# A change to a kernel

A Trainium2 kernel in Tile for eight cores. Each change is traced through the code before it is run; then its result is given, and at the end why.

## The inputs

From the reference program:

~~~python
kernel_name = 'mk_hybrid_d1_jaxref_r8_85569f'
~~~

The reference program's inputs, by name, type and shape, before any split over the cores:

~~~text
L0_attn_a_hidden_states: bfloat16 [2, 1024, 512]
L0_attn_a_Wq: bfloat16 [512, 512]
L0_attn_a_Wc: bfloat16 [512, 64]
L0_attn_a_Wk: bfloat16 [64, 512]
L0_attn_a_Wv: bfloat16 [64, 512]
L0_attn_a_Wo: bfloat16 [512, 512]
L0_attn_b_w_attn: bfloat16 [512, 1536]
L0_attn_b_b_attn: bfloat16 [1536]
L0_attn_b_w_proj: bfloat16 [512, 512]
L0_attn_b_b_proj: bfloat16 [512]
L0_ffn_lora_A: bfloat16 [8, 16, 512]
L0_ffn_lora_B: bfloat16 [8, 512, 16]
L0_ffn_W: bfloat16 [512, 512]
L0_ffn_bias: bfloat16 [512]
L0_ffn_lora_weights: bfloat16 [8]
~~~

## The kernel

This version passes the check below.

~~~python
import math
import ml_dtypes
import numpy as np
import concourse.bass as bass
import concourse.tile as tile
from concourse import mybir
from concourse.libnrt import PhysicalAddress, get_dma_mask_from_physical, logical_to_physical_core_id
BF = mybir.dt.bfloat16
F32 = mybir.dt.float32
HF = mybir.dt.float16
ALU = mybir.AluOpType
ACTF = mybir.ActivationFunctionType
POOL = mybir.EngineType.Pool
NODE = 128
EPS = 1e-5
CHUNKS = [(0, 4), (4, 2), (6, 2)]
SHIFT_A = 60.0
SHIFT_B = 50.0
RATE = 1.0
AHEAD = 4
LAG = 2
def input_shard_spec():
    return {}
def _phys(lg, par):
    return logical_to_physical_core_id(lg, par, trn_type="TRN2")
def _engines(ps, dsts, per):
    taken, out = 0, []
    for pd in dsts:
        free = get_dma_mask_from_physical(ps, pd) & ~taken
        mine = [e for e in range(16) if free >> e & 1][:per]
        assert len(mine) == per, (ps, pd, hex(free))
        m = sum(1 << e for e in mine)
        taken |= m
        out.append(m)
    return out
def _bf(a):
    return np.asarray(a, np.float32).astype(ml_dtypes.bfloat16)
def _tables():
    pos = np.arange(1024, dtype=np.float32)
    inv = (1.0 / np.float32(10000.0) ** (np.arange(0, 16, 2, dtype=np.float32) / np.float32(16))).astype(np.float32)
    fr = inv[:, None] * pos[None, :]
    cos16 = np.cos(np.concatenate([fr, fr], 0)).astype(np.float32)
    sin16 = np.sin(np.concatenate([fr, fr], 0)).astype(np.float32)
    sin16[:8] *= -1.0
    cos = np.tile(cos16, (8, 1))
    sin = np.tile(sin16, (8, 1))
    base = np.float32(2 ** (-2 ** (-(math.log2(32) - 3))))
    slopes = (base ** np.arange(1, 33, dtype=np.float32)).astype(np.float32)
    s16 = slopes * np.float32(16)
    s1 = _bf(s16).astype(np.float32)
    s2 = _bf(s16 - s1).astype(np.float32)
    ph, pl = np.floor(pos / 32) * 32, pos % 32
    qrow = np.stack([np.ones_like(pos)] * 3 + [ph, pl, ph, pl, np.zeros_like(pos)])
    krow = np.zeros((4, 8, 8, 1024), np.float32)
    for g in range(4):
        for i in range(8):
            h = 8 * g + i
            t = (s1[h].astype(np.float64) + s2[h].astype(np.float64)) * pos
            for j in range(3):
                krow[g, j, i] = _bf(t).astype(np.float32)
                t = t - krow[g, j, i]
            krow[g, 3:5, i] = -s1[h]
            krow[g, 5:7, i] = -s2[h]
    hm = np.zeros((128, 8), np.float32)
    for h in range(8):
        hm[16 * h:16 * h + 16, h] = 1.0
    return cos.astype(np.float16), sin.astype(np.float16), _bf(qrow), _bf(krow), _bf(np.eye(128)), hm
class Kern:
    def __init__(self, tc, ins, outs):
        self.tc, self.nc, self.ins, self.out = tc, tc.nc, ins, outs[0]
        self.i = {k.replace("L0_", ""): v for k, v in ins.items()}
    def sb(self, shape, dt, name):
        return self.pool.tile(shape, dt, name=name)
    def ms(self, shape, dt):
        return self.psum.tile(shape, dt, name="ms", tag="ms", bufs=2)
    def load(self):
        nc, I = self.nc, self.i
        cos, sin, qrow, krow, ident, hm = _tables()
        t = {n: nc.inline_tensor(a, name="tb_" + n) for n, a in
             dict(cos=cos, sin=sin, qrow=qrow, krow=krow, ident=ident, hm=hm).items()}
        sb = self.sb
        S, A = nc.sync, nc.scalar
        self.xt = sb([128, 8, 512], BF, "xt")
        self.id_t = sb([128, 128], BF, "ident")
        self.hm = sb([128, 8], F32, "hm")
        self.wq = sb([128, 4, 128], BF, "wq")
        self.wqr = sb([128, 4, 8, 2, 8], BF, "wqr")
        self.wc = sb([128, 4, 128], BF, "wc")
        self.wk = sb([128, 128], BF, "wk")
        self.wkr = sb([128, 8, 2, 8], BF, "wkr")
        self.wv = sb([128, 128], BF, "wv")
        self.cos = sb([128, 1024], HF, "cos")
        self.sin = sb([128, 1024], HF, "sin")
        self.ident = self.id_t[:]
        for w in (self.wc, self.wk, self.wv):
            nc.vector.memset(w[:], 0.0)
        for grp in range(2):
            lo = 64 * (1 - grp)
            nc.gpsimd.memset(self.qb[lo:lo + 64, grp, :], 0.0)
            nc.gpsimd.memset(self.kzb[lo:lo + 64, 4 * grp:4 * grp + 4, :].rearrange("p a c -> p (a c)"), 0.0)
        A.dma_start(out=self.id_t[:], in_=t["ident"][:, :])
        A.dma_start(out=self.wc[:, :, 0:64], in_=I["attn_a_Wc"][:, :].rearrange("(k p) c -> p k c", p=128))
        A.dma_start(out=self.cos[:], in_=t["cos"][:, :])
        A.dma_start(out=self.sin[:], in_=t["sin"][:, :])
        A.dma_start(out=self.hm[:], in_=t["hm"][:, :])
        pid = S.partition_id()
        g, b = pid % 4, pid // 4
        xr = I["attn_a_hidden_states"][:, :, :].rearrange("b (t p) d -> p (b t) d", p=128)
        cols = bass.ds(g * 128, 128)
        for i in range(2):
            S.dma_start(out=self.xt[:, 2 * i:2 * i + 2, :], in_=xr[:, bass.ds(b * 8 + 2 * i, 2), :])
        S.dma_start(out=self.wk[0:64, :], in_=I["attn_a_Wk"][:, cols])
        S.dma_start(out=self.wq[:], in_=I["attn_a_Wq"][:, cols].rearrange("(k p) c -> p k c", p=128))
        S.dma_start(out=self.wv[0:64, :], in_=I["attn_a_Wv"][:, cols])
        for i in range(2, 4):
            S.dma_start(out=self.xt[:, 2 * i:2 * i + 2, :], in_=xr[:, bass.ds(b * 8 + 2 * i, 2), :])
        self.xo = sb([128, 2, 512], BF, "xo")
        self.wo = sb([128, 4, 512], BF, "wo")
        self.wp = sb([128, 4, 512], BF, "wp")
        self.w = sb([128, 4, 512], BF, "w")
        self.la = sb([128, 512], BF, "la")
        self.lb = sb([128, 4, 8, 16], BF, "lb")
        self.lw = sb([128, 1], BF, "lw")
        self.br = sb([128, 2, 512], BF, "br")
        self.wat = sb([128, 4, 3, 128], BF, "wat")
        self.bqk = sb([128, 2], BF, "bqk")
        self.bv = sb([128, 128], BF, "bv")
        S.dma_start(out=self.w[:], in_=I["ffn_W"][:, :].rearrange("(o p) d -> p o d", p=128))
        S.dma_start(out=self.la[:], in_=I["ffn_lora_A"][:, :, :].rearrange("n r d -> (n r) d"))
        for o in range(4):
            S.dma_start(out=self.lb[:, o], in_=I["ffn_lora_B"][:, 128 * o:128 * o + 128, :].rearrange("n p r -> p n r"))
        for n in range(8):
            S.dma_start(out=self.lw[16 * n:16 * n + 16, :],
                        in_=I["ffn_lora_weights"][n:n + 1].rearrange("(a b) -> a b", b=1).broadcast_to([16, 1]))
        for s in range(2):
            S.dma_start(out=self.xo[:, s:s + 1, :], in_=xr[:, bass.ds(b * 8 + 4 * s + g, 1), :])
        S.dma_start(out=self.wo[:], in_=I["attn_a_Wo"][:, :].rearrange("(k p) c -> p k c", p=128))
        S.dma_start(out=self.br[:, 0, :], in_=I["ffn_bias"][:].rearrange("(a d) -> a d", a=1).broadcast_to([128, 512]))
        S.dma_start(out=self.br[:, 1, :], in_=I["attn_b_b_proj"][:].rearrange("(a d) -> a d", a=1).broadcast_to([128, 512]))
        war = I["attn_b_w_attn"][:, :].rearrange("(k p) (s c) -> p k s c", p=128, s=3)
        for s in (1, 0, 2):
            S.dma_start(out=self.wat[:, :, s, :], in_=war[:, :, s, cols])
        ba = I["attn_b_b_attn"][:].rearrange("(s c o) -> s c o", s=3, o=1)
        for s in range(2):
            S.dma_start(out=self.bqk[:, s:s + 1], in_=ba[s, cols, :])
        S.dma_start(out=self.bv[:], in_=I["attn_b_b_attn"][:].rearrange("(s a c) -> s a c", s=3, a=1)[2, :, cols].broadcast_to([128, 128]))
        for grp in range(2):
            lo = 64 * (1 - grp)
            S.dma_start(out=self.qb[lo:lo + 8, grp, :], in_=t["qrow"][:, :])
            S.dma_start(out=self.kzb[lo:lo + 8, 4 * grp:4 * grp + 4, :],
                        in_=t["krow"][bass.ds(g, 1), :, 4 * grp:4 * grp + 4, :].rearrange("o p a c -> (o p) a c"))
        S.dma_start(out=self.wp[:], in_=I["attn_b_w_proj"][:, :].rearrange("(k p) c -> p k c", p=128))
    def clear(self):
        G = self.nc.gpsimd
        G.memset(self.va[:].rearrange("p a b c -> p (a b) c")[:, :, 16:17], 1.0)
        G.memset(self.vb[:].rearrange("p a b c -> p (a b) c")[:, :, 16:17], 1.0)
        for f in self.fin:
            G.memset(f[:].rearrange("p a b c -> p (a b c)"), 0.0)
    def transpose_out(self, xn, dst, eng, dt=BF):
        nc = self.nc
        ps = self.ms([128, 4, 128], dt)
        ident = self.ident if dt == BF else self.ident_h[:]
        for k in range(4):
            nc.tensor.transpose(ps[:, k, :], xn[:, 128 * k:128 * k + 128], ident)
        if eng == "act":
            nc.scalar.copy(out=dst, in_=ps[:])
        else:
            nc.vector.tensor_copy(out=dst, in_=ps[:])
    def ln_pre(self, h):
        nc = self.nc
        st = self.wk_pool.tile([128, 4, 6], F32, name="st", tag="st")
        mv = self.wk_pool.tile([128, 4, 2], F32, name="mv", tag="mv")
        rs = self.wk_pool.tile([128, 4], F32, name="rs", tag="rs")
        for half in range(2):
            for j in (2 * half, 2 * half + 1):
                nc.vector.bn_stats(out=st[:, j, :], in_=self.xt[:, 4 * h + j, :])
                nc.vector.bn_aggr(out=mv[:, j, :], in_=st[:, j, :])
            sl = slice(2 * half, 2 * half + 2)
            if h == 0:
                nc.scalar.activation(out=rs[:, sl], in_=mv[:, sl, 1], func=ACTF.Ln, bias=self.eps[:])
                nc.scalar.activation(out=rs[:, sl], in_=rs[:, sl], func=ACTF.Exp, scale=-0.5)
            else:
                nc.vector.tensor_scalar(out=rs[:, sl], in0=mv[:, sl, 1], scalar1=EPS, scalar2=None, op0=ALU.add)
                nc.gpsimd.tensor_tensor(out=rs[:, sl], in0=rs[:, sl], in1=self.mhalf[:].broadcast_to([128, 2]), op=ALU.pow)
        yield 2
        for j in range(4):
            xn = self.wk_pool.tile([128, 512], HF, name="xn", tag="xn")
            nc.vector.tensor_scalar(out=xn[:], in0=self.xt[:, 4 * h + j, :], scalar1=mv[:, j, 0:1], scalar2=rs[:, j:j + 1],
                                    op0=ALU.subtract, op1=ALU.mult)
            t = 4 * h + j
            self.transpose_out(xn, self.lnT[:, :, 128 * t:128 * t + 128], "act" if h == 0 else "dve", HF)
            yield 1
    def evac(self, out, in_, h):
        if h == 0:
            self.nc.scalar.copy(out=out, in_=in_)
        else:
            self.nc.vector.tensor_copy(out=out, in_=in_)
    def lat(self, h):
        nc = self.nc
        ps = self.ms([128, 512], F32)
        for k in range(4):
            nc.tensor.matmul(ps[:], lhsT=self.wc[:, k, :], rhs=self.lnT[:, k, 512 * h:512 * h + 512], start=k == 0, stop=k == 3)
            if k < 3:
                yield 0
        self.evac(self.latT[:, 512 * h:512 * h + 512], ps[:], h)
        yield 2
    def rope(self, get, dst, h):
        nc = self.nc
        sl = slice(512 * h, 512 * h + 512)
        t = []
        for v, tab in enumerate((self.cos, self.sin)):
            ps = self.ms([128, 512], F32)
            for _ in get(v, ps):
                yield 0
            x = self.wk_pool.tile([128, 512], F32, name=f"t{v}", tag=f"t{v}")
            nc.vector.tensor_tensor(out=x[:], in0=ps[:], in1=tab[:, sl], op=ALU.mult)
            t.append(x)
            yield 1
        nc.vector.tensor_tensor(out=dst, in0=t[0][:], in1=t[1][:], op=ALU.add)
    def q_a(self, h):
        nc = self.nc
        def get(v, ps):
            for k in range(4):
                w = self.wq[:, k, :] if v == 0 else self.wqr[:, k].rearrange("p a b c -> p (a b c)")
                nc.tensor.matmul(ps[:], lhsT=w, rhs=self.lnT[:, k, 512 * h:512 * h + 512], start=k == 0, stop=k == 3)
                if k < 3:
                    yield
        yield from self.rope(get, self.qa[:, 512 * h:512 * h + 512], h)
    def k_a(self, h):
        nc = self.nc
        def get(v, ps):
            w = self.wk[:] if v == 0 else self.wkr[:].rearrange("p a b c -> p (a b c)")
            nc.tensor.matmul(ps[:], lhsT=w, rhs=self.latT[:, 512 * h:512 * h + 512], start=True, stop=True)
            return ()
        kc = self.wk_pool.tile([128, 512], HF, name="kc", tag="kc", bufs=2)
        yield from self.rope(get, kc[:], h)
        self.kc_a[h] = kc
    def kz_a(self, h, hs):
        for i in hs:
            self.nc.vector.tensor_scalar(out=self.kza[:, i, 512 * h:512 * h + 512], in0=self.kc_a[h][:], scalar1=self.hm[:, i:i + 1],
                                         scalar2=None, op0=ALU.mult)
    def v_a(self, h):
        nc = self.nc
        ps = self.ms([128, 4, 128], F32)
        for j in range(4):
            t = 4 * h + j
            nc.tensor.matmul(ps[:, j, :], lhsT=self.latT[:, 128 * t:128 * t + 128], rhs=self.wv[:], start=True, stop=True)
        self.evac(self.va[:, 4 * h:4 * h + 4, :, 0:16], ps[:].rearrange("p t (h d) -> p t h d", h=8), h)
        yield 1
    def prep_early(self):
        nc = self.nc
        self.ident_h = self.sb([128, 128], HF, "identh")
        nc.scalar.copy(out=self.ident_h[:], in_=self.ident)
        for half in range(2):
            nc.gpsimd.tensor_copy(out=self.wkr[:, :, half, :],
                                  in_=self.wk[:].rearrange("p (h s d) -> p h s d", h=8, s=2)[:, :, 1 - half, :])
        for half in range(2):
            nc.gpsimd.tensor_copy(out=self.wqr[:, :, :, half, :],
                                  in_=self.wq[:].rearrange("p k (h s d) -> p k h s d", h=8, s=2)[:, :, :, 1 - half, :])
    def prep_lora(self):
        nc = self.nc
        self.lbT = self.sb([128, 512], BF, "lbT")
        self.weff = self.sb([128, 4, 512], BF, "weff")
        lw32 = self.sb([128, 1], F32, "lw32")
        nc.vector.tensor_scalar(out=lw32[:], in0=self.lw[:], scalar1=2.0, scalar2=None, op0=ALU.mult)
        ps = self.ms([128, 512], BF)
        for o in range(4):
            nc.tensor.transpose(ps[:, 128 * o:128 * o + 128], self.lb[:, o].rearrange("p n r -> p (n r)"), self.ident)
        nc.vector.tensor_scalar(out=self.lbT[:], in0=ps[:], scalar1=lw32[:], scalar2=None, op0=ALU.mult)
        self.bqk32 = self.sb([128, 2], F32, "bqk32")
        nc.vector.tensor_copy(out=self.bqk32[:], in_=self.bqk[:])
        yield 1
        for d in range(4):
            ps = self.ms([128, 512], F32)
            nc.tensor.matmul(ps[:], lhsT=self.la[:, 128 * d:128 * d + 128], rhs=self.lbT[:], start=True, stop=False, skip_group_check=True)
            yield 0
            for o in range(4):
                nc.tensor.matmul(ps[:, 128 * o:128 * o + 128], lhsT=self.w[:, o, 128 * d:128 * d + 128], rhs=self.ident,
                                 start=False, stop=o == 3, skip_group_check=True)
            nc.vector.tensor_copy(out=self.weff[:, d, :], in_=ps[:])
            yield 1
    def sc(self):
        return self.psum.tile([128, 2, 512], F32, name="sc", tag="sc", bufs=2)
    def units(self, ph):
        us = []
        for c, (t0, nt) in enumerate(CHUNKS):
            nh = 4 // nt
            nhg = 8 // nh
            last = 7 if ph == "a" else t0 + nt - 1
            order = [(hg, kt) for hg in range(nhg) for kt in range(last + 1)]
            if ph == "a" and c == 0:
                order = [(hg, kt) for half in range(2) for hg in range(nhg) for kt in range(4 * half, 4 * half + 4)]
            for hg, kt in order:
                us.append(dict(ph=ph, c=c, t0=t0, nt=nt, nh=nh, hg=hg, hs=range(hg * nh, hg * nh + nh), kt=kt,
                               qs=t0 if ph == "a" else max(t0, kt),
                               bank=(ph, c, hg // 4), off=68 * (hg % 4), first=kt == 0 and hg % 4 == 0, last=kt == last,
                               end=kt == last and hg == nhg - 1, begin=kt == 0 and hg == 0))
        return us
    def S(self, u):
        nc = self.nc
        sc = u["sc"] = self.psum.tile([128, 512], F32, name="sc", tag="sc", bufs=4)
        n = 128 * (u["t0"] + u["nt"] - u["qs"])
        u["n"], u["W"] = n, 128 * u["nt"]
        for i, h in enumerate(u["hs"]):
            o = sc[:, i * u["W"]:i * u["W"] + n]
            kt = slice(128 * u["kt"], 128 * u["kt"] + 128)
            q = slice(128 * u["qs"], 128 * u["qs"] + n)
            kz, qq = (self.kza, self.qa[:, q]) if u["ph"] == "a" else (self.kzb, self.qb[:, h // 4, q])
            nc.tensor.matmul(o, lhsT=kz[:, h, kt], rhs=qq, start=True, stop=True, skip_group_check=True)
    def E(self, u):
        nc = self.nc
        n, W, nh = u["n"], u["W"], u["nh"]
        p = u["p"] = self.wk_pool.tile([128, 512], BF, name="pt", tag="pt", bufs=8)
        src = u["sc"][:].rearrange("p (h w) -> p h w", w=W)[:, :, 0:n]
        dst = p[:].rearrange("p (h w) -> p h w", w=W)[:, :, 0:n]
        if u["ph"] == "a":
            nc.scalar.activation(out=dst, in_=src, func=ACTF.Exp, scale=0.25, bias=-SHIFT_A)
        else:
            nc.scalar.activation(out=dst, in_=src, func=ACTF.Exp, scale=1.0 / 16.0, bias=-SHIFT_B)
            if u["kt"] >= u["t0"]:
                d = dst[:, :, 0:128]
                nc.gpsimd.affine_select(out=d, in_=d, pattern=[[0, nh], [1, 128]], compare_op=ALU.is_ge, fill=self.zero,
                                        base=0, channel_multiplier=-1)
    def PV(self, u):
        nc = self.nc
        first = u["first"]
        if first:
            self.pvs[u["bank"]] = self.psum.tile([128, 512], F32, name="pv", tag="pv", bufs=2)
        pv = self.pvs[u["bank"]]
        v = self.va if u["ph"] == "a" else self.vb
        d = u["qs"] - u["t0"]
        for i, h in enumerate(u["hs"]):
            for j in range(d, u["nt"]):
                idx = u["off"] + 17 * (j * u["nh"] + i)
                nc.tensor.matmul(pv[:, idx:idx + 17],
                                 lhsT=u["p"][:, i * u["W"] + 128 * (j - d):i * u["W"] + 128 * (j - d) + 128],
                                 rhs=v[:, u["kt"], h, :], start=first, stop=u["last"], skip_group_check=True)
                first = False
        if u["last"]:
            self.norm(u)
        if u["end"]:
            self.att_out(u["ph"], u["c"])
    def norm(self, u):
        nc = self.nc
        nt, nh = u["nt"], u["nh"]
        c0 = (64 if u["ph"] == "b" else 0) + 8 * u["t0"] + u["hg"] * 4
        rc = self.rc[:, c0:c0 + 4]
        pv = self.pvs[u["bank"]][:, u["off"]:u["off"] + 68].rearrange("p (x e) -> p x e", e=17)
        nc.vector.reciprocal(out=rc, in_=pv[:, :, 16])
        dst = self.at[u["ph"]][:, u["t0"]:u["t0"] + nt, u["hg"] * nh:u["hg"] * nh + nh, :]
        nc.vector.tensor_tensor(out=dst, in0=pv[:, :, 0:16].rearrange("p (j h) d -> p j h d", h=nh),
                                in1=rc.rearrange("p (j h o) -> p j h o", h=nh, o=1).broadcast_to([128, nt, nh, 16]), op=ALU.mult)
    def att_out(self, ph, c):
        nc = self.nc
        t0, nt = CHUNKS[c]
        ps = self.ms([128, 4, 128], BF)
        for j in range(nt):
            nc.tensor.transpose(ps[:, j, :], self.at[ph][:, t0 + j].rearrange("p h d -> p (h d)"), self.ident)
        nc.vector.tensor_copy(out=self.atT[ph][:, t0:t0 + nt, :], in_=ps[:, 0:nt, :])
        self.send_tiles(ph, c)
    def arms(self):
        for arm in self.tc.SwitchCoreId([POOL], n=4 * NODE):
            r = arm.logical % 8
            base = (arm.logical - r) % NODE
            par = arm.node_id_4 & 1
            yield arm, r, [_phys(base + j, par) for j in range(8)]
    def tr(self, src, dst, pd, m, sem):
        pa = PhysicalAddress.from_phys(pd)
        return bass.RemoteDMATransfer(dma_engine_mask=m, src=src, dst=bass.Dst(dst, rid=pa.rid, pnc=pa.pnc, write_sem=sem.sem))
    def send_tiles(self, ph, c):
        t0, nt = CHUNKS[c]
        sem, recv = self.sem[ph][c], self.a2[ph][c]
        for arm, r, ps in self.arms():
            own = [ps[r // 4 * 4 + j] for j in range(4)]
            ms = _engines(arm.pa.phys, own, 4)
            self.cc.remote_dma_fused([self.tr(self.atT[ph][:, t0 + (j - t0) % nt, :], recv[:, r % 4, :], own[j], ms[j], sem)
                                      for j in range(4)])
    def recv_tiles(self, ph, c):
        self.cc.wait_inc(self.sem[ph][c], 16, acquire=[self.a2[ph][c][:]])
    def send_ln(self, c):
        t0, nt = CHUNKS[c]
        sem = self.sem["g"][c]
        for arm, r, ps in self.arms():
            if r % 4 in [(t0 + j) % 4 for j in range(nt)]:
                dst = [ps[r // 4 * 4 + j] for j in range(4)]
                ms = _engines(arm.pa.phys, dst, 4)
                t = 4 * (t0 // 4) + r % 4
                self.cc.remote_dma_fused([self.tr(self.l2o[c][:], self.l2[c][:, t - t0], dst[j], ms[j], sem) for j in range(4)])
    def recv_ln(self, c):
        self.cc.wait_inc(self.sem["g"][c], 4 * CHUNKS[c][1], acquire=[self.l2[c][:]])
    def send_out(self, c):
        t0, nt = CHUNKS[c]
        sem = self.sem["o"][c]
        recv = self.fin[c]
        for arm, r, ps in self.arms():
            if r % 4 in [(t0 + j) % 4 for j in range(nt)]:
                m = _engines(arm.pa.phys, [ps[0]], 8)
                j = r % 4 - t0 % 4
                self.cc.remote_dma_fused([self.tr(self.x4[c][:], recv[:, r // 4, j], ps[0], m[0], sem)])
            if r == 0:
                self.cc.wait_inc(sem, 2 * nt * 8, acquire=[recv[:]])
    def store(self, c):
        t0, nt = CHUNKS[c]
        for b in range(2):
            self.nc.sync.dma_start(out=self.out[b, 128 * t0:128 * (t0 + nt), :].rearrange("(t p) d -> p t d", p=128),
                                   in_=self.fin[c][:, b])
    def ln_tile(self, x, name):
        nc = self.nc
        st = self.wk_pool.tile([128, 6], F32, name="st1", tag="st1")
        mv = self.wk_pool.tile([128, 2], F32, name="mv1", tag="mv1")
        rs = self.wk_pool.tile([128, 1], F32, name="rs1", tag="rs1")
        nc.vector.bn_stats(out=st[:], in_=x[:])
        nc.vector.bn_aggr(out=mv[:], in_=st[:])
        nc.vector.tensor_scalar(out=mv[:, 1:2], in0=mv[:, 1:2], scalar1=EPS, scalar2=None, op0=ALU.add)
        nc.gpsimd.tensor_tensor(out=rs[:], in0=mv[:, 1:2], in1=self.mhalf[:], op=ALU.pow)
        xn = self.wk_pool.tile([128, 512], BF, name="xn1", tag="xn1")
        nc.vector.tensor_scalar(out=xn[:], in0=x[:], scalar1=mv[:, 0:1], scalar2=rs[:], op0=ALU.subtract, op1=ALU.mult)
        return xn
    def lin(self, lhs, w):
        nc = self.nc
        ps = self.ms([128, 512], F32)
        for k in range(4):
            nc.tensor.matmul(ps[:], lhsT=lhs(k), rhs=w[:, k, :], start=k == 0, stop=k == 3)
            if k < 3:
                yield 0
        return ps
    def padd(self, x, which, name):
        y = self.wk_pool.tile([128, 512], F32, name=name, tag=name, bufs=2)
        self.nc.vector.tensor_tensor(out=y[:], in0=x[:], in1=self.br[:, which, :], op=ALU.add)
        return y
    def ffn(self, xn, res, dst):
        nc = self.nc
        lT = self.wk_pool.tile([128, 4, 128], BF, name="lT", tag="lT")
        self.transpose_out(xn, lT[:], "dve")
        yield 1
        ps = yield from self.lin(lambda k: lT[:, k, :], self.weff)
        nc.vector.tensor_tensor(out=dst[:], in0=ps[:], in1=res[:], op=ALU.add)
    def mid(self, c):
        nc = self.nc
        slot = 0 if c == 0 else 1
        self.recv_tiles("a", c)
        ps = yield from self.lin(lambda k: self.a2["a"][c][:, k, :], self.wo)
        x1 = self.wk_pool.tile([128, 512], F32, name="x1", tag="x1", bufs=2)
        nc.vector.tensor_tensor(out=x1[:], in0=ps[:], in1=self.xo[:, slot, :], op=ALU.add)
        xn = self.ln_tile(x1, "m1")
        x1b = self.padd(x1, 0, "x1b")
        yield 5
        x2 = self.wk_pool.tile([128, 512], F32, name="x2", tag="x2", bufs=2)
        yield from self.ffn(xn, x1b, x2)
        xn = self.ln_tile(x2, "m2")
        self.nc.vector.tensor_tensor(out=self.x2[c][:], in0=x2[:], in1=self.br[:, 1, :], op=ALU.add)
        yield 5
        self.transpose_out(xn, self.l2o[c][:], "dve")
        self.send_ln(c)
        yield 8
        self.recv_ln(c)
        yield from self.qkv(c)
    def qkv(self, c):
        nc = self.nc
        t0, nt = CHUNKS[c]
        n = 128 * nt
        sl = slice(128 * t0, 128 * t0 + n)
        l2 = self.l2[c]
        for s in (1, 0):
            ps = self.ms([128, 512], F32)
            for k in range(4):
                nc.tensor.matmul(ps[:, 0:n], lhsT=self.wat[:, k, s, :], rhs=l2[:, :, k, :], start=k == 0, stop=k == 3)
                if k < 3 and (nt == 4 or k == 1):
                    yield 0
            if s == 0:
                for grp in range(2):
                    r = slice(64 * grp, 64 * grp + 64)
                    nc.vector.tensor_scalar(out=self.qb[r, grp, sl], in0=ps[r, 0:n], scalar1=self.bqk32[r, 0:1], scalar2=None, op0=ALU.add)
            else:
                kc = self.wk_pool.tile([128, 512], BF, name="kcb", tag="kcb", bufs=2)
                nc.vector.tensor_scalar(out=kc[:, 0:n], in0=ps[:, 0:n], scalar1=self.bqk32[:, 1:2], scalar2=None, op0=ALU.add)
                for i in range(8):
                    r = slice(64 * (i // 4), 64 * (i // 4) + 64)
                    nc.vector.tensor_scalar(out=self.kzb[r, i, sl], in0=kc[r, 0:n], scalar1=self.hm[r, i:i + 1],
                                            scalar2=None, op0=ALU.mult)
            yield 1
        ps = self.ms([128, 4, 128], F32)
        for j in range(nt):
            for k in range(4):
                nc.tensor.matmul(ps[:, j, :], lhsT=l2[:, j, k, :], rhs=self.wat[:, k, 2, :], start=k == 0, stop=k == 3)
            if j < nt - 1:
                yield 0
        nc.vector.tensor_tensor(out=self.vb[:, t0:t0 + nt, :, 0:16], in0=ps[:, 0:nt].rearrange("p t (h d) -> p t h d", h=8),
                                in1=self.bv[:].rearrange("p (o h d) -> p o h d", o=1, h=8).broadcast_to([128, nt, 8, 16]), op=ALU.add)
        yield 1
    def tail(self, c):
        nc = self.nc
        self.recv_tiles("b", c)
        ps = yield from self.lin(lambda k: self.a2["b"][c][:, k, :], self.wp)
        x3 = self.wk_pool.tile([128, 512], F32, name="x3", tag="x3", bufs=2)
        nc.vector.tensor_tensor(out=x3[:], in0=ps[:], in1=self.x2[c][:], op=ALU.add)
        xn = self.ln_tile(x3, "m3")
        x3b = self.padd(x3, 0, "x3b")
        yield 5
        yield from self.ffn(xn, x3b, self.x4[c])
        self.send_out(c)
        self.store(c)
        yield 1
    def run(self):
        tc, nc = self.tc, self.nc
        with (
            tc.sbuf_pool(name="sb", bufs=1) as self.pool,
            tc.sbuf_pool(name="wkp", bufs=2) as self.wk_pool,
            tc.tile_pool(name="ps", bufs=1, space=bass.MemoryType.PSUM) as self.psum,
        ):
            sb = self.sb
            self.eps = sb([128, 1], F32, "eps")
            self.mhalf = sb([128, 1], F32, "mhalf")
            self.pvs = {}
            self.zt = sb([128, 512], BF, "zt")
            nc.gpsimd.memset(self.zt[:], 0.0)
            self.rc = sb([128, 128], F32, "rc")
            self.lnT = sb([128, 4, 1024], HF, "lnT")
            self.latT = sb([128, 1024], HF, "latT")
            self.qa = sb([128, 1024], HF, "qa")
            self.kza = sb([128, 8, 1024], HF, "kza")
            self.va = sb([128, 8, 8, 17], BF, "va")
            self.vb = sb([128, 8, 8, 17], BF, "vb")
            self.qb = sb([128, 2, 1024], BF, "qb")
            self.kzb = sb([128, 8, 1024], BF, "kzb")
            self.kc_a = {}
            self.at = {p: sb([128, 8, 8, 16], BF, "at" + p) for p in "ab"}
            self.atT = {p: sb([128, 8, 128], BF, "atT" + p) for p in "ab"}
            self.a2 = {p: [sb([128, 4, 128], BF, f"a2{p}{c}") for c in range(3)] for p in "ab"}
            self.l2o = [sb([128, 4, 128], BF, f"l2o{c}") for c in range(3)]
            self.l2 = [sb([128, nt, 4, 128], BF, f"l2_{c}") for c, (_, nt) in enumerate(CHUNKS)]
            self.x2 = [sb([128, 512], F32, f"x2_{c}") for c in range(3)]
            self.x4 = [sb([128, 512], BF, f"x4_{c}") for c in range(3)]
            self.fin = [sb([128, 2, nt, 512], BF, f"fin{c}") for c, (_, nt) in enumerate(CHUNKS)]
            nc.vector.memset(self.eps[:], EPS)
            nc.vector.memset(self.mhalf[:], -0.5)
            nc.scalar.preload_act_table_set("natural_log_exp_and_others")
            self.load()
            self.prep_early()
            self.clear()
            self.zero = nc.gpsimd.to_reg(0.0)
            shared = [t[:] for p in "ab" for t in self.a2[p]] + [t[:] for t in self.l2] + [t[:] for t in self.fin]
            with tc.collective(replica_groups=[list(range(8))], shared_outs=shared, sems=12) as self.cc:
                s = self.cc.sems
                self.sem = {"a": s[0:3], "b": s[3:6], "g": s[6:9], "o": s[9:12]}
                with tc.manual_schedule(engines={mybir.EngineType.PE, mybir.EngineType.Activation, mybir.EngineType.DVE, POOL}):
                    self.body()
    def warm(self, n):
        ps = self.ms([128, 512], F32)
        for _ in range(n):
            self.nc.tensor.matmul(ps[:], lhsT=self.zt[:, 0:128], rhs=self.zt[:], start=True, stop=True)
    def body(self):
        def go(gen, n=0):
            for _ in gen:
                pass
        self.warm(16)
        g = self.ln_pre(0)
        next(g)
        for _ in range(4):
            next(g)
            self.warm(2)
        go(self.lat(0))
        self.warm(2)
        qg = self.q_a(0)
        while next(qg) == 0:
            pass
        go(self.k_a(0))
        self.kz_a(0, range(2))
        go(qg)
        go(self.v_a(0))
        def half1():
            self.kz_a(0, (2, 3))
            yield from self.ln_pre(1)
            self.kz_a(0, range(4, 8))
            yield from self.lat(1)
            yield from self.k_a(1)
            self.kz_a(1, range(2))
            yield from self.v_a(1)
            for i in range(2, 8, 2):
                self.kz_a(1, [i, i + 1])
                yield 1
            yield from self.q_a(1)
            yield from self.prep_lora()
        us = self.units("a") + self.units("b")
        N = len(us)
        end = {(u["ph"], u["c"]): k for k, u in enumerate(us) if u["end"]}
        starts = {0: [half1()]}
        mids = [self.mid(c) for c in range(3)]
        for c in range(3):
            starts.setdefault(end["a", c] + LAG + 5, []).append(mids[c])
        for c in range(2):
            starts.setdefault(end["b", c] + LAG + 6, []).append(self.tail(c))
        active = []
        hold = None
        credit = 0.0
        def step(item, k):
            nonlocal hold
            r = next(item[0], None)
            hold = item if r == 0 else None
            if r is None:
                active.remove(item)
            elif r > 1:
                item[1] = k + r
            return r is not None
        def finish(item, k):
            while item in active and step(item, k):
                pass
        for u in us[:AHEAD]:
            self.S(u)
        for k, u in enumerate(us):
            self.E(u)
            if k + AHEAD < N:
                nxt = us[k + AHEAD]
                if nxt["ph"] == "b" and nxt["begin"]:
                    while hold is not None and hold[0] is not mids[nxt["c"]]:
                        step(hold, k)
                    for it in [a for a in active if a[0] is mids[nxt["c"]]]:
                        finish(it, k)
                self.S(nxt)
            if k >= LAG:
                self.PV(us[k - LAG])
            active += [[g_, k] for g_ in starts.pop(k, [])]
            credit = min(credit + RATE * u["n"] * u["nh"] / 512, 2.0)
            while credit >= 1.0:
                item = hold or next((a for a in active if a[1] <= k), None)
                if item is None:
                    break
                step(item, k)
                credit -= 1.0
        for u in us[-LAG:]:
            self.PV(u)
        for it in list(active):
            finish(it, N)
        for _ in self.tail(2):
            pass
def kernel(tc, ins, outs):
    Kern(tc, ins, outs).run()
~~~

## The check

Each version is built for the chip and then run in the instruction-level simulator with its race detector on. The run must end, and the outputs must be finite and agree with the reference within bounds. A version can fail by a data race, a semaphore race, a deadlock, NaN or inf, wrong values, a read of memory that it has not written, or a refusal by the build. The simulator fills memory that was never written with NaN and refuses most reads of bytes that still belong to an earlier tile. Tile gives a tile its slot at its first write; tiles of one tag take their slots in the order in which the code first writes them, while other ready work may be reordered; a deadlock over slots is found when the kernel is built.

## Change 1, to the kernel above

~~~diff
--- before.py
+++ after.py
@@ -182,14 +182,17 @@
             else:
                 nc.vector.tensor_scalar(out=rs[:, sl], in0=mv[:, sl, 1], scalar1=EPS, scalar2=None, op0=ALU.add)
                 nc.gpsimd.tensor_tensor(out=rs[:, sl], in0=rs[:, sl], in1=self.mhalf[:].broadcast_to([128, 2]), op=ALU.pow)
-        yield 2
-        for j in range(4):
-            xn = self.wk_pool.tile([128, 512], HF, name="xn", tag="xn")
-            nc.vector.tensor_scalar(out=xn[:], in0=self.xt[:, 4 * h + j, :], scalar1=mv[:, j, 0:1], scalar2=rs[:, j:j + 1],
-                                    op0=ALU.subtract, op1=ALU.mult)
-            t = 4 * h + j
-            self.transpose_out(xn, self.lnT[:, :, 128 * t:128 * t + 128], "act" if h == 0 else "dve", HF)
-            yield 1
+            yield 1.6
+        xn = {}
+        for j in range(5):
+            if j < 4:
+                xn[j] = self.wk_pool.tile([128, 512], HF, name="xn", tag="xn", bufs=3)
+                nc.vector.tensor_scalar(out=xn[j][:], in0=self.xt[:, 4 * h + j, :], scalar1=mv[:, j, 0:1], scalar2=rs[:, j:j + 1],
+                                        op0=ALU.subtract, op1=ALU.mult)
+            if j > 0:
+                t = 4 * h + j - 1
+                self.transpose_out(xn[j - 1], self.lnT[:, :, 128 * t:128 * t + 128], "act" if h == 0 else "dve", HF)
+            yield 0.9
     def evac(self, out, in_, h):
         if h == 0:
             self.nc.scalar.copy(out=out, in_=in_)
@@ -203,7 +206,7 @@
             if k < 3:
                 yield 0
         self.evac(self.latT[:, 512 * h:512 * h + 512], ps[:], h)
-        yield 2
+        yield 1.0
     def rope(self, get, dst, h):
         nc = self.nc
         sl = slice(512 * h, 512 * h + 512)
@@ -215,7 +218,7 @@
             x = self.wk_pool.tile([128, 512], F32, name=f"t{v}", tag=f"t{v}")
             nc.vector.tensor_tensor(out=x[:], in0=ps[:], in1=tab[:, sl], op=ALU.mult)
             t.append(x)
-            yield 1
+            yield 0.3
         nc.vector.tensor_tensor(out=dst, in0=t[0][:], in1=t[1][:], op=ALU.add)
     def q_a(self, h):
         nc = self.nc
@@ -246,7 +249,7 @@
             t = 4 * h + j
             nc.tensor.matmul(ps[:, j, :], lhsT=self.latT[:, 128 * t:128 * t + 128], rhs=self.wv[:], start=True, stop=True)
         self.evac(self.va[:, 4 * h:4 * h + 4, :, 0:16], ps[:].rearrange("p t (h d) -> p t h d", h=8), h)
-        yield 1
+        yield 0.5
     def prep_early(self):
         nc = self.nc
         self.ident_h = self.sb([128, 128], HF, "identh")
@@ -269,7 +272,7 @@
         nc.vector.tensor_scalar(out=self.lbT[:], in0=ps[:], scalar1=lw32[:], scalar2=None, op0=ALU.mult)
         self.bqk32 = self.sb([128, 2], F32, "bqk32")
         nc.vector.tensor_copy(out=self.bqk32[:], in_=self.bqk[:])
-        yield 1
+        yield 1.2
         for d in range(4):
             ps = self.ms([128, 512], F32)
             nc.tensor.matmul(ps[:], lhsT=self.la[:, 128 * d:128 * d + 128], rhs=self.lbT[:], start=True, stop=False, skip_group_check=True)
@@ -278,7 +281,7 @@
                 nc.tensor.matmul(ps[:, 128 * o:128 * o + 128], lhsT=self.w[:, o, 128 * d:128 * d + 128], rhs=self.ident,
                                  start=False, stop=o == 3, skip_group_check=True)
             nc.vector.tensor_copy(out=self.weff[:, d, :], in_=ps[:])
-            yield 1
+            yield 0.5
     def sc(self):
         return self.psum.tile([128, 2, 512], F32, name="sc", tag="sc", bufs=2)
     def units(self, ph):
@@ -338,8 +341,6 @@
                 first = False
         if u["last"]:
             self.norm(u)
-        if u["end"]:
-            self.att_out(u["ph"], u["c"])
     def norm(self, u):
         nc = self.nc
         nt, nh = u["nt"], u["nh"]
@@ -352,12 +353,14 @@
                                 in1=rc.rearrange("p (j h o) -> p j h o", h=nh, o=1).broadcast_to([128, nt, nh, 16]), op=ALU.mult)
     def att_out(self, ph, c):
         nc = self.nc
+        yield 1.0
         t0, nt = CHUNKS[c]
         ps = self.ms([128, 4, 128], BF)
         for j in range(nt):
             nc.tensor.transpose(ps[:, j, :], self.at[ph][:, t0 + j].rearrange("p h d -> p (h d)"), self.ident)
         nc.vector.tensor_copy(out=self.atT[ph][:, t0:t0 + nt, :], in_=ps[:, 0:nt, :])
         self.send_tiles(ph, c)
+        yield 3.2
     def arms(self):
         for arm in self.tc.SwitchCoreId([POOL], n=4 * NODE):
             r = arm.logical % 8
@@ -404,7 +407,7 @@
         for b in range(2):
             self.nc.sync.dma_start(out=self.out[b, 128 * t0:128 * (t0 + nt), :].rearrange("(t p) d -> p t d", p=128),
                                    in_=self.fin[c][:, b])
-    def ln_tile(self, x, name):
+    def ln_tile(self, x):
         nc = self.nc
         st = self.wk_pool.tile([128, 6], F32, name="st1", tag="st1")
         mv = self.wk_pool.tile([128, 2], F32, name="mv1", tag="mv1")
@@ -413,6 +416,7 @@
         nc.vector.bn_aggr(out=mv[:], in_=st[:])
         nc.vector.tensor_scalar(out=mv[:, 1:2], in0=mv[:, 1:2], scalar1=EPS, scalar2=None, op0=ALU.add)
         nc.gpsimd.tensor_tensor(out=rs[:], in0=mv[:, 1:2], in1=self.mhalf[:], op=ALU.pow)
+        yield 2.2
         xn = self.wk_pool.tile([128, 512], BF, name="xn1", tag="xn1")
         nc.vector.tensor_scalar(out=xn[:], in0=x[:], scalar1=mv[:, 0:1], scalar2=rs[:], op0=ALU.subtract, op1=ALU.mult)
         return xn
@@ -432,27 +436,28 @@
         nc = self.nc
         lT = self.wk_pool.tile([128, 4, 128], BF, name="lT", tag="lT")
         self.transpose_out(xn, lT[:], "dve")
-        yield 1
+        yield 0.9
         ps = yield from self.lin(lambda k: lT[:, k, :], self.weff)
         nc.vector.tensor_tensor(out=dst[:], in0=ps[:], in1=res[:], op=ALU.add)
     def mid(self, c):
         nc = self.nc
         slot = 0 if c == 0 else 1
+        yield from self.att_out("a", c)
         self.recv_tiles("a", c)
         ps = yield from self.lin(lambda k: self.a2["a"][c][:, k, :], self.wo)
         x1 = self.wk_pool.tile([128, 512], F32, name="x1", tag="x1", bufs=2)
         nc.vector.tensor_tensor(out=x1[:], in0=ps[:], in1=self.xo[:, slot, :], op=ALU.add)
-        xn = self.ln_tile(x1, "m1")
+        xn = yield from self.ln_tile(x1)
         x1b = self.padd(x1, 0, "x1b")
-        yield 5
+        yield 0.8
         x2 = self.wk_pool.tile([128, 512], F32, name="x2", tag="x2", bufs=2)
         yield from self.ffn(xn, x1b, x2)
-        xn = self.ln_tile(x2, "m2")
+        xn = yield from self.ln_tile(x2)
         self.nc.vector.tensor_tensor(out=self.x2[c][:], in0=x2[:], in1=self.br[:, 1, :], op=ALU.add)
-        yield 5
+        yield 0.8
         self.transpose_out(xn, self.l2o[c][:], "dve")
         self.send_ln(c)
-        yield 8
+        yield 4.0
         self.recv_ln(c)
         yield from self.qkv(c)
     def qkv(self, c):
@@ -478,7 +483,7 @@
                     r = slice(64 * (i // 4), 64 * (i // 4) + 64)
                     nc.vector.tensor_scalar(out=self.kzb[r, i, sl], in0=kc[r, 0:n], scalar1=self.hm[r, i:i + 1],
                                             scalar2=None, op0=ALU.mult)
-            yield 1
+            yield 0.5
         ps = self.ms([128, 4, 128], F32)
         for j in range(nt):
             for k in range(4):
@@ -487,20 +492,21 @@
                 yield 0
         nc.vector.tensor_tensor(out=self.vb[:, t0:t0 + nt, :, 0:16], in0=ps[:, 0:nt].rearrange("p t (h d) -> p t h d", h=8),
                                 in1=self.bv[:].rearrange("p (o h d) -> p o h d", o=1, h=8).broadcast_to([128, nt, 8, 16]), op=ALU.add)
-        yield 1
+        yield 0.5
     def tail(self, c):
         nc = self.nc
+        yield from self.att_out("b", c)
         self.recv_tiles("b", c)
         ps = yield from self.lin(lambda k: self.a2["b"][c][:, k, :], self.wp)
         x3 = self.wk_pool.tile([128, 512], F32, name="x3", tag="x3", bufs=2)
         nc.vector.tensor_tensor(out=x3[:], in0=ps[:], in1=self.x2[c][:], op=ALU.add)
-        xn = self.ln_tile(x3, "m3")
+        xn = yield from self.ln_tile(x3)
         x3b = self.padd(x3, 0, "x3b")
-        yield 5
+        yield 0.8
         yield from self.ffn(xn, x3b, self.x4[c])
         self.send_out(c)
         self.store(c)
-        yield 1
+        yield 0.5
     def run(self):
         tc, nc = self.tc, self.nc
         with (
@@ -556,8 +562,9 @@
         self.warm(16)
         g = self.ln_pre(0)
         next(g)
-        for _ in range(4):
-            next(g)
+        next(g)
+        next(g)
+        for _ in g:
             self.warm(2)
         go(self.lat(0))
         self.warm(2)
@@ -578,7 +585,7 @@
             yield from self.v_a(1)
             for i in range(2, 8, 2):
                 self.kz_a(1, [i, i + 1])
-                yield 1
+                yield 0.5
             yield from self.q_a(1)
             yield from self.prep_lora()
         us = self.units("a") + self.units("b")
@@ -587,23 +594,24 @@
         starts = {0: [half1()]}
         mids = [self.mid(c) for c in range(3)]
         for c in range(3):
-            starts.setdefault(end["a", c] + LAG + 5, []).append(mids[c])
+            starts.setdefault(end["a", c] + LAG, []).append(mids[c])
         for c in range(2):
-            starts.setdefault(end["b", c] + LAG + 6, []).append(self.tail(c))
+            starts.setdefault(end["b", c] + LAG, []).append(self.tail(c))
         active = []
+        now = 0.0
         hold = None
         credit = 0.0
-        def step(item, k):
-            nonlocal hold
+        def step(item):
+            nonlocal hold, now
             r = next(item[0], None)
             hold = item if r == 0 else None
             if r is None:
                 active.remove(item)
-            elif r > 1:
-                item[1] = k + r
+            elif r > 0:
+                item[1] = now + r
             return r is not None
-        def finish(item, k):
-            while item in active and step(item, k):
+        def finish(item):
+            while item in active and step(item):
                 pass
         for u in us[:AHEAD]:
             self.S(u)
@@ -613,24 +621,28 @@
                 nxt = us[k + AHEAD]
                 if nxt["ph"] == "b" and nxt["begin"]:
                     while hold is not None and hold[0] is not mids[nxt["c"]]:
-                        step(hold, k)
+                        step(hold)
                     for it in [a for a in active if a[0] is mids[nxt["c"]]]:
-                        finish(it, k)
+                        finish(it)
                 self.S(nxt)
             if k >= LAG:
                 self.PV(us[k - LAG])
-            active += [[g_, k] for g_ in starts.pop(k, [])]
-            credit = min(credit + RATE * u["n"] * u["nh"] / 512, 2.0)
+            active += [[g_, now] for g_ in starts.pop(k, [])]
+            cols = u["n"] * u["nh"]
+            steps = 0
+            credit = min(credit + RATE * cols / 512, 1.99)
             while credit >= 1.0:
-                item = hold or next((a for a in active if a[1] <= k), None)
+                item = hold or next((a for a in active if a[1] <= now), None)
                 if item is None:
                     break
-                step(item, k)
+                step(item)
+                steps += 1
                 credit -= 1.0
+            now += max(cols * 0.000833 + 0.051, cols * 0.00071 + 0.27 * steps)
         for u in us[-LAG:]:
             self.PV(u)
         for it in list(active):
-            finish(it, N)
+            finish(it)
         for _ in self.tail(2):
             pass
 def kernel(tc, ins, outs):
~~~

### Trace

**Step 1. The diff, hunk by hunk.**
- `ln_pre`: the statistics yield moves inside `for half` (1.6, twice). The normalise/transpose loop becomes a five-trip pipeline. Tag `xn` goes to `bufs=3` (it was the pool's 2), and each trip yields 0.9.
- `lat`, `rope`, `v_a`, `prep_lora`: yields become 1.0, 0.3, 0.5, 1.2 and 0.5.
- `PV`/`att_out`: `att_out` becomes a generator (an `ms` tile, `at`, `atT`, a send), called from `mid` and `tail`.
- `ln_tile`: becomes a generator with `yield 2.2` before `xn1`.
- `ffn`, `mid`, `qkv`, `tail`: new yields.
- `body`: the prologue drives `ln_pre(0)` with three `next` calls and then a loop; `half1` yields 0.5; mids and tails start at end + LAG.
- Scheduler: delays are compared with `now` in place of `k`; the credit cap is 1.99.

**Step 2. Prologue.** `ln_pre(0)` yields twice for the halves and five times for j = 0..4. Three `next` calls reach j=0, and `for _ in g` runs j=1..4. All eight `rs`/`mv` parts used are written first: both halves precede j=0. `lnT` tiles 0..3 are written at j=1..4, before `go(self.lat(0))`. Closed.

**Step 3. `xn` slots.** On trip j, `xn[j]` is written and `xn[j-1]` is read by the transposes. At j=3 the third slot rotation reuses the slot of `xn[0]`, whose transposes were issued at j=1. Growth is 1 KiB per partition. No slot cycle arises here.

**Step 4. `att_out` moved.** `end` for (a,0) is unit 63. PV(63) is emitted at k=65, and the start key is 63+2=65, popped after `self.PV(us[k - LAG])`. For (b,0) the end is 64+32+32+32−1=159 and the start is 161, again after PV(159). `norm` therefore writes `at` before it is read. Its `ms` tile opens after `yield 1.0` and is copied out before `yield 3.2`, so none stays open across a positive yield.

**Step 5. Steps per unit.** A unit of chunk 0 in phase a has n=512 and nh=1, so `cols`=512 and credit grows by 1.0. With the cap at 1.99, one step leaves at most 0.99, so each unit takes at most one step. `now` grows by max(0.4775, 0.3635+0.27·steps): 0.4775 with no step, 0.6335 with one.

**Step 6. Is all of `half1` still emitted ahead of its readers?** `half1` is the only item in `active` at first. Its order is `kz_a(0, (2, 3))`, then all of `ln_pre(1)`, then `kz_a(0, range(4, 8))`. `now` at the start of each k:
- k=0, now 0: step; heads 2,3 and statistics half 0; ready at 1.6.
- k=1 (0.6335), k=2 (1.111), k=3 (1.5885): not ready.
- k=4 (2.066): step; statistics half 1; ready at 3.666.
- k=5 (2.6995), k=6 (3.177), k=7 (3.6545): not ready.
- k=8 (4.132): trip j=0; ready at 5.032.
- k=9 (4.7655): not ready. k=10 (5.243): j=1; ready at 6.143.
- k=11 (5.8765): not ready. k=12 (6.354): j=2; ready at 7.254.
- k=13 (6.9875): not ready. k=14 (7.465): j=3; ready at 8.365.
- k=15 (8.0985): not ready. k=16 (8.576): j=4; ready at 9.476.
- k=17 (9.2095): not ready. k=18 (9.687): `ln_pre(1)` ends, and heads 4..7 of `kza` columns 0:512 are written.

**Step 7. The readers of those heads.** For phase a, c=0: nh=4//4=1 and nhg=8, with order `for half ... for hg ... for kt in 4*half..`. Units 0..3 use head 0, 4..7 head 1, 8..11 head 2, 12..15 head 3, and 16..19 head 4. At k the loop issues `self.S(us[k + AHEAD])` with AHEAD=4, before the stepping loop. Head 2 (unit 8) is read at k=4 and was written at k=0: good. Head 4 (unit 16) is read at k=12 by `lhsT=kz[:, h, kt]`, which is `self.kza[:, 4, 0:128]`. Its only writer comes at k=18. Units 16..21 (heads 4 and 5) are all issued by k=17, ahead of the write.

**Step 8. Does anything else fill those bytes?** `load` memsets `qb` and `kzb`, not `kza`. `clear` fills `va`, `vb` and `fin`. The prologue writes `kza` heads 0 and 1 only, and `half1` adds 2 and 3. The forced `finish` applies only to phase b. Program order defines the dependency here, so the later `kz_a` would only be ordered after the read, not before it. Nothing supplies the data.

**Step 9. Contrast with the old schedule.** Old yields: k=0 ready at 2; k=2 with credit 2 runs j=0 and j=1; k=3 j=2; k=4 j=3; k=5 writes heads 4..7. That was well before k=12, so the late write comes from the new delays.

**Step 10. Remaining deadlines.** `lat(1)` steps at k=18..21. `k_a(1)` then runs at k=23..24, and k=25 (13.9655) writes kza half 1 for heads 0,1 plus `v_a(1)`. Unit 32 is issued at k=28, so that holds. Heads 2..7 follow within a few units, ahead of units 40 and later. `qa` half 1 is needed at k=60, comfortably later.

**Step 11. Weighing.** The fault of step 7 is fixed when the Python loop runs, so it is present on every schedule. The matmul of unit 16 takes stationary data from never-written SBUF, which the simulator holds as NaN. The unwritten read precedes any NaN in an output. The forecast is a read of memory never written, on `kza` head 4.

Verdict before the run: it reads memory that it has not written, or goes out of bounds (chance of passing: 3 in 100).

### Result

The version read memory that it had not written, or went out of bounds.

~~~text
concourse.bass_interp.WorkerFailure: Worker process crashed during simulation: 1 (exit code 1), 2 (exit code 1), 3 (exit code 1), 4 (exit code 1), 5 (exit code 1), 6 (exit code 1), 7 (exit code 1), 8 (exit code 1)
Worker 1 raised RuntimeError: Attempt to read data for sbuf tensor kza_111 (id: 13) accessed memory that's uninitialized
(The other workers' errors are in this exception's `raised`, and on stderr.)
~~~

## Trying a fix

Step 7 found it: `kza_111` is `self.kza`, and unit 16 reads head 4 at k=12 while `self.kz_a(0, range(4, 8))` comes at k=18. All 8 workers exit with code 1; worker 1's message names `kza_111`. Heads 4..7 need writers ahead of `ln_pre(1)`'s delays.

~~~diff
--- before.py
+++ after.py
@@ -577,7 +577,6 @@
         go(self.v_a(0))
         def half1():
-            self.kz_a(0, (2, 3))
+            self.kz_a(0, range(2, 8))
             yield from self.ln_pre(1)
-            self.kz_a(0, range(4, 8))
             yield from self.lat(1)
             yield from self.k_a(1)
~~~

All six remaining heads of columns 0:512 are written at k=0, from a finished `kc_a[0]`; heads 4..7 are first read from k=12. No yield moves: half 1 of `kza` starts at k=25 before k=28, `qa` closes at k=37 before k=60, `weff` at k=47 before k=65. No buffer is added. The remaining risk is a hidden fault in the later interleaving of `mid` and `tail`, where at most two are live for two slots per tag. Chance of passing: 88 in 100.

The patched version passed the check.

The run confirms that writing heads 2..7 at k=0 cures the fault; the patched version was not run on a chip. It keeps every new yield but gives up the spread: the six head writes now stand together. "Heads 4..7 need writers ahead of `ln_pre(1)`'s delays" is too strong: writers emitted after the first of its two 1.6 yields, at k=4, or after the second, at k=8, would also precede k=12. Each change kept is not proven alone.

## Why change 1 failed

The deciding rule is the check's: a matmul's read of SBUF bytes that no instruction has written is refused. Tile orders a later write behind an earlier read in program order and cannot move it ahead.

Before the change, short delays counted in units put the writes of heads 4..7 seven units ahead of their first read; no line enforced that distance.

On a chip the code gives harm (not run): the matmul would take leftover SBUF bytes as keys and the scores of heads 4 and 5 would be wrong.

The trace in hindsight. The forecast was right, and by the true cause. Steps 6 and 7 decided it: the clock values of step 6 and the unit numbers of step 7 recount exactly. Step 7's "Units 16..21" by k=17 is correct, and unit 22 is also issued at k=18 before the stepping loop.

One false statement, in step 8: "`clear` fills `va`, `vb`". It sets only `[:, :, 16:17]` of each; this does not touch the finding.

Step 9's old schedule recounts to k=5. The failing run fits the finding that nothing else fills those heads of `kza`, but does not reach the moved `att_out`; the patched version keeps it, and passes. The trace named no second fault, and the patched run showed none.

To carry over. When a change alters the yields or the clock of an interleaving scheduler, recompute at which unit each producer is emitted and compare it with the unit whose look-ahead issue first reads those bytes.
